# A change to a kernel

A Trainium2 kernel in Tile. Each change is traced through the code before it is run; then its result is given, and at the end why.

## The inputs

From the reference program:

~~~python
kernel_name = 'mk_flamingo_gated_d1_seqx_r4_21e41c'
~~~

The reference program's inputs, by name, type and shape:

~~~text
x: float32 [8, 256, 512]
ctx_2048: float32 [8, 256, 512]
g_xattn: float32 [1]
g_ffn: float32 [1]
L0_ffn_norm_w: float32 [512]
L0_ffn_gate_w: float32 [16, 512]
L0_ffn_gate_b: float32 [16]
L0_ffn_w1: float32 [16, 1024, 512]
L0_ffn_b1: float32 [16, 1024]
L0_ffn_w2: float32 [16, 512, 512]
L0_ffn_b2: float32 [16, 512]
~~~

## The kernel

This version passes the check below. Parts that the changes do not touch are left out, as marked.

~~~python
from contextlib import ExitStack
import concourse.bass as bass
import concourse.tile as tile
from concourse import mybir
from concourse.bass import ts
from concourse.masks import make_identity
from concourse._compat import with_exitstack
F32 = mybir.dt.float32
I32 = mybir.dt.int32
U32 = mybir.dt.uint32
AF = mybir.ActivationFunctionType
ALU = mybir.AluOpType
AX = mybir.AxisListType
PSUM = bass.MemoryType.PSUM
P = 128
ALPHA = 1.702
# ... lines 17 to 25 stand in the diff
    tc: tile.TileContext,
    x: bass.AP,
    kv: bass.AP,
    g_xattn: bass.AP,
    g_ffn: bass.AP,
    norm_w: bass.AP,
    gate_w: bass.AP,
    gate_b: bass.AP,
    w1: bass.AP,
    b1: bass.AP,
    w2: bass.AP,
    b2: bass.AP,
    out: bass.AP,
):
    nc = tc.nc
    B, D, N = x.shape
    E, _, HC, _, I = w1.shape
    H = N
    IC = I // P
    DC = D // P
    NCH = N // P
# ... lines 47 to 56 stand in the diff
    one = ctx.enter_context(tc.tile_pool(name="one", bufs=1))
    ps_h = ctx.enter_context(tc.tile_pool(name="ps_h", bufs=4, space=PSUM))
    ps_y = ctx.enter_context(tc.tile_pool(name="ps_y", bufs=2, space=PSUM))
# ... lines 60 to 70 stand in the diff
    nc.scalar.dma_start(out=gf_raw, in_=g_ffn.partition_broadcast(P))
    nw = const.tile([P, HC], F32, name="nw")
    nc.scalar.dma_start(out=nw, in_=norm_w)
    gw = const.tile([P, HC, E], F32, name="gw")
# ... lines 75 to 81 stand in the diff
    make_identity(nc, ident)
    ones = const.tile([P, P], F32, name="ones")
    nc.gpsimd.memset(ones, 1.0)
    ahead = const.tile([P, P], F32, name="ahead")
    nc.gpsimd.affine_select(
        out=ahead,
        in_=ones,
        pattern=[[1, P]],
        compare_op=ALU.is_gt,
        fill=0.0,
        base=0,
        channel_multiplier=-1,
    )
    eps = const.tile([P, 1], F32, name="eps")
    nc.gpsimd.memset(eps, EPS)
    eps2 = const.tile([P, 1], F32, name="eps2")
    nc.gpsimd.memset(eps2, EPS * EPS)
    upto = const.tile([P, P], F32, name="upto")
    nc.gpsimd.iota(
        upto, [[1, P]], base=0, channel_multiplier=0,
        allow_small_or_imprecise_dtypes=True,
    )
    part = const.tile([P, 1], F32, name="part")
    nc.gpsimd.iota(
        part, [[0, 1]], base=0, channel_multiplier=1,
        allow_small_or_imprecise_dtypes=True,
    )
    tok = const.tile([P, NT], F32, name="tok")
    nc.gpsimd.iota(
# ... lines 111 to 141 stand in the diff
    for h in range(2):
        nc.gpsimd.dma_start(
            out=table.rearrange("(h p r) c -> h p (r c)", h=2, p=P)[h], in_=empty
        )
    gx = const.tile([P, 1], F32, name="gx")
    nc.scalar.activation(gx, gx_raw, AF.Tanh)
    gf = const.tile([P, 1], F32, name="gf")
    nc.scalar.activation(gf, gf_raw, AF.Tanh)
    taken = [
        const.tile([P, DC, E], F32, name=f"taken{b}") for b in range(B + 1)
    ]
    nc.gpsimd.memset(taken[0], 0.0)
# ... lines 154 to 180 stand in the diff
            xs[b] = ap.tile([P, DC, N], F32, tag="x", name=f"xs{b}", bufs=4)
            nc.sync.dma_start(
                out=xs[b], in_=x[b].rearrange("(c p) n -> p c n", p=P)
            )
            kvs[b] = ap.tile([P, DC, N], F32, tag="kv", name=f"kv{b}", bufs=3)
            nc.sync.dma_start(
                out=kvs[b], in_=kv[b].rearrange("(c p) n -> p c n", p=P)
# ... lines 188 to 201 stand in the diff
                st = ap.tile([P, 6], F32, tag="st", name=f"st{kind}_{b}_{c}", bufs=3)
                nc.vector.bn_stats(st, xs[b][:, c, :])
                nc.vector.bn_aggr(mv[:, c, :], st)
            return mv
        def first_norm(b):
            mv = stats(b, 1)
            sd = ap.tile([P, DC], F32, tag="sd1", name=f"sd1_{b}")
            nc.scalar.activation(sd, mv[:, :, 1], AF.Sqrt, bias=eps)
            rs = ap.tile([P, DC], F32, tag="rs1", name=f"rs1_{b}")
            nc.vector.reciprocal(rs, sd)
            q = ap.tile([P, DC, N], F32, tag="q", name=f"q{b}")
            for c in range(DC):
                nc.vector.tensor_scalar(
                    q[:, c, :],
                    xs[b][:, c, :],
                    mv[:, c, 0:1],
                    rs[:, c : c + 1],
                    ALU.subtract,
                    ALU.mult,
                )
            return q
        def scores(b, q):
            kvT = ap.tile([P, NCH, D], F32, tag="kvT", name=f"kvT{b}")
            for n0 in range(0, NCH, 2):
                pt = ps_t.tile([P, 2, D], F32, tag="t", name=f"pkv{b}_{n0}")
                for k in range(2):
                    for c in range(DC):
                        nc.tensor.transpose(
                            pt[:, k, ts(c, P)], kvs[b][:, c, ts(n0 + k, P)], ident
                        )
                nc.scalar.copy(kvT[:, n0 : n0 + 2, :], pt)
            sc = ap.tile([P, NCH, N], F32, tag="sc", name=f"sc{b}")
            for n in range(NCH):
                ps = ps_h.tile([P, N], F32, tag="h", name=f"psc{b}_{n}")
                for c in range(DC):
                    nc.tensor.matmul(
                        ps,
                        q[:, c, ts(n, P)],
                        kvs[b][:, c, :],
                        start=(c == 0),
                        stop=(c == DC - 1),
                    )
                nc.scalar.activation(sc[:, n, :], ps, AF.Sigmoid, scale=D**-0.5)
            return kvT, sc
        def attend(b, kvT, sc):
            for c in range(DC):
                po = ps_y.tile([P, N], F32, tag="y", name=f"pav{b}_{c}")
                for n in range(NCH):
                    nc.tensor.matmul(
                        po,
                        kvT[:, n, ts(c, P)],
                        sc[:, n, :],
                        start=(n == 0),
                        stop=(n == NCH - 1),
                    )
                nc.vector.scalar_tensor_tensor(
                    xs[b][:, c, :], po, gx, xs[b][:, c, :], ALU.mult, ALU.add
                )
        us, lgs = {}, {}
        def second_norm(b):
            mv = stats(b, 2)
            sd = ap.tile([P, 2, DC], F32, tag="sd2", name=f"sd2_{b}")
            nc.scalar.activation(sd[:, 0, :], mv[:, :, 1], AF.Sqrt, bias=eps)
            nc.scalar.activation(
                sd[:, 1, :], mv[:, :, 1], AF.Sqrt, bias=eps2, scale=1.0 + EPS
            )
            rs = ap.tile([P, 2, DC], F32, tag="rs2", name=f"rs2_{b}")
            nc.vector.reciprocal(rs, sd)
            mr = ap.tile([P, 2, DC], F32, tag="mr", name=f"mr_{b}")
            nc.vector.scalar_tensor_tensor(
                mr,
                mv[:, :, 0].unsqueeze(1).to_broadcast([P, 2, DC]),
                -1.0,
                rs,
                ALU.mult,
                ALU.mult,
            )
            us[b] = ap.tile([P, DC, H], F32, tag="u", name=f"u{b}")
            for c in range(DC):
                nc.scalar.activation(
# ... lines 282 to 284 left out
                    bias=mr[:, 1, c : c + 1],
                    scale=rs[:, 1, c : c + 1],
                )
                nc.sync.dma_start(
                    out=t_rows[ts(b * DC + c, P), :], in_=us[b][:, c, :]
                )
            ss = ap.tile([P, 2, DC], F32, tag="ss", name=f"ss{b}")
            nc.vector.tensor_scalar(ss[:, 0, :], rs[:, 0, :], gf, 1.0, ALU.mult, ALU.add)
            nc.vector.tensor_scalar(ss[:, 1, :], mr[:, 0, :], gf, None, ALU.mult)
            for c in range(DC):
                nc.scalar.activation(
# ... lines 296 to 298 left out
                    bias=ss[:, 1, c : c + 1],
                    scale=ss[:, 0, c : c + 1],
                )
                nc.scalar.dma_start(
                    out=out_rows[ts(b * DC + c, P), :], in_=xs[b][:, c, :]
                )
        def logits(b):
            tT = ap.tile([P, HC, D], F32, tag="tT", name=f"tT{b}", bufs=1)
            for c in range(DC):
                pt = ps_t.tile([P, HC, P], F32, tag="t", name=f"ptT{b}_{c}")
                for k in range(HC):
                    nc.tensor.transpose(pt[:, k, :], us[b][:, c, ts(k, P)], ident)
                nc.vector.tensor_tensor(
                    tT[:, :, ts(c, P)],
                    pt,
                    nw.unsqueeze(2).to_broadcast([P, HC, P]),
                    ALU.mult,
                )
            pl = ps_y.tile([E, D], F32, tag="y", name=f"pl{b}")
            for k in range(HC):
                nc.tensor.matmul(
                    pl, gw[:, k, :], tT[:, k, :], start=(k == 0), stop=(k == HC - 1)
                )
            lT = ap.tile([E, D], F32, tag="lT", name=f"lT{b}")
            nc.vector.tensor_scalar(lT, pl, gbc, None, ALU.add)
            plt = ps_t.tile([P, DC, E], F32, tag="t", name=f"plt{b}")
            for c in range(DC):
                nc.tensor.transpose(plt[:, c, :], lT[:, ts(c, P)], ident[0:E, 0:E])
# ... lines 327 to 329 left out
        def pick(b):
            lg = lgs.pop(b)
            top = ap.tile([P, DC, 8], F32, tag="top", name=f"top{b}")
            idx = ap.tile([P, DC, 8], U32, tag="idx", name=f"idx{b}")
            for c in range(DC):
                nc.vector.max(top[:, c, :], lg[:, c, :])
                nc.vector.max_index(idx[:, c, :], top[:, c, :], lg[:, c, :])
            idf = ap.tile([P, DC, K], F32, tag="idf", name=f"idf{b}")
            nc.vector.tensor_copy(idf, idx[:, :, 0:K])
            sel = ap.tile([P, DC, K, E], F32, tag="sel", name=f"sel{b}")
            nc.vector.tensor_tensor(
                sel,
                upto[:, 0:E].unsqueeze(1).unsqueeze(1).to_broadcast([P, DC, K, E]),
                idf.unsqueeze(3).to_broadcast([P, DC, K, E]),
                ALU.is_equal,
            )
            mask = ap.tile([P, DC, E], F32, tag="mask", name=f"mask{b}")
            nc.vector.tensor_reduce(
                mask, sel.rearrange("p c k e -> p c e k"), AX.X, ALU.add
            )
            nc.vector.tensor_tensor(
                taken[b][:, 1, :], taken[b][:, 0, :], mask[:, 0, :], ALU.add
            )
            nc.vector.tensor_tensor(
                taken[b + 1][:, 0, :], taken[b][:, 1, :], mask[:, 1, :], ALU.add
            )
            picks[b] = top, sel, mask
        def place(b):
            top, sel, mask = picks.pop(b)
            pp = ps_y.tile([P, DC, E], F32, tag="y", name=f"pp{b}")
            nc.tensor.matmul(pp, ahead, mask, start=True, stop=False)
            nc.tensor.matmul(pp, ones, taken[b], start=False, stop=True)
            pe = ap.tile([P, DC, E], F32, tag="pe", name=f"pe{b}")
            nc.vector.tensor_tensor(
                pe, pp, ebase.unsqueeze(1).to_broadcast([P, DC, E]), ALU.add
            )
            ws = ap.tile([P, DC, K, E], F32, tag="ws", name=f"ws{b}")
            nc.vector.tensor_tensor(
                ws, sel, pe.unsqueeze(2).to_broadcast([P, DC, K, E]), ALU.mult
            )
            slot = ap.tile([P, DC * K], F32, tag="slot", name=f"slot{b}")
            nc.vector.tensor_reduce(
                slot, ws.rearrange("p c k e -> p (c k) e"), AX.X, ALU.add
            )
            sloti = ap.tile([P, DC * K], I32, tag="sloti", name=f"sloti{b}", bufs=B)
            nc.vector.tensor_copy(sloti, slot)
            ex = ap.tile([P, DC, K], F32, tag="ex", name=f"ex{b}")
            nc.vector.tensor_tensor(
                ex,
                top[:, :, 0:K],
                top[:, :, 0:1].to_broadcast([P, DC, K]),
                ALU.subtract,
            )
            nc.scalar.activation(ex, ex, AF.Exp)
            sm = ap.tile([P, DC], F32, tag="sm", name=f"sm{b}")
            nc.vector.tensor_reduce(sm, ex, AX.X, ALU.add)
            nc.vector.reciprocal(sm, sm)
            pair = ap.tile([P, DC, K, 2], F32, tag="pair", name=f"pair{b}", bufs=B)
            nc.vector.scalar_tensor_tensor(
                pair[:, :, :, 1],
                ex,
                gf,
                sm.unsqueeze(2).to_broadcast([P, DC, K]),
                ALU.mult,
                ALU.mult,
            )
            nc.vector.tensor_copy(
                pair[:, :, :, 0],
                tok[:, ts(b, DC)].unsqueeze(2).to_broadcast([P, DC, K]),
            )
            for c in range(DC):
                for k in range(K):
                    j = c * K + k
                    put = nc.gpsimd.indirect_dma_start(
                        out=table,
                        out_offset=bass.IndirectOffsetOnAxis(
                            ap=sloti[:, j : j + 1], axis=0
                        ),
                        in_=pair[:, c, k, :],
                        in_offset=None,
                    )
                    for other in puts:
                        tc.declare_no_dep(
                            put.ins, other.ins, reason="each slot is written once"
                        )
                    puts.append(put)
        puts = []
        made, held = {}, {}
        made[0] = first_norm(0)
        for b in range(B):
            if b + 2 < B:
# ... lines 421 to 428 stand in the diff
            if b > 2:
                place(b - 3)
            if b > 0:
                attend(b - 1, *held.pop(b - 1))
                second_norm(b - 1)
            if b > 1:
                logits(b - 2)
                pick(b - 2)
        place(B - 3)
        attend(B - 1, *held.pop(B - 1))
        second_norm(B - 1)
        logits(B - 2)
        pick(B - 2)
        place(B - 2)
        logits(B - 1)
        pick(B - 1)
# ... lines 445 to 457 stand in the diff
    held_tiles = {
        tag: [pool.tile(shape, F32, name=f"{tag}{i}") for i in range(n)]
# ... lines 460 to 466 stand in the diff
    ]
    held_tiles["t"] = [
        ps_t.tile([P, HC, P], F32, tag="t", name=f"pt{i}") for i in range(2)
    ]
# ... lines 471 to 757 stand in the diff
    "g_xattn",
    "g_ffn",
    "L0_ffn_norm_w",
    "L0_ffn_gate_w",
    "L0_ffn_gate_b",
    "L0_ffn_w1",
    "L0_ffn_b1",
    "L0_ffn_w2",
    "L0_ffn_b2",
]
def _laid_out(name, a):
    if name == "L0_ffn_norm_w":
        return a.reshape(-1, P).T
    if name == "L0_ffn_gate_w":
        return a.reshape(a.shape[0], -1, P).transpose(2, 1, 0)
    if name == "L0_ffn_w1":
        e, o, h = a.shape
        return a.reshape(e, o // 2, 2, h // P, P).transpose(0, 4, 3, 2, 1)
    if name == "L0_ffn_b1":
        e, o = a.shape
        return a.reshape(e, o // 2 // P, P, 2).transpose(2, 0, 3, 1)
    if name == "L0_ffn_w2":
        e, d, i = a.shape
        return a.reshape(e, d, i // P, P).transpose(0, 3, 2, 1)
    return a
def kernel(**inputs):
    import numpy as _np
    import concourse.bacc as _bacc
    import concourse.tile as _tile
    from concourse import mybir as _mybir
    from concourse.bass_utils import run_bass_kernel_spmd as _run
    nc = _bacc.Bacc("TRN2", target_bir_lowering=False, num_devices=1)
    arrays, args = {}, []
    for name in _INS:
        a = _np.ascontiguousarray(_laid_out(name, _np.asarray(inputs[name])))
        arrays[f"in_{name}_dram"] = a
        args.append(
            nc.dram_tensor(
                f"in_{name}_dram", a.shape, _mybir.dt.from_np(a.dtype), kind="ExternalInput"
            ).ap()
        )
    shape = inputs["x"].shape
    o = nc.dram_tensor("out_0_dram", shape, F32, kind="ExternalOutput").ap()
    with _tile.TileContext(nc) as tc:
        kernel_body(tc, *args, o)
    r = _run(nc, [arrays], core_ids=[0])
    return r.results[0]["out_0_dram"]
~~~

## The check

Each version is built for the chip and then run in the instruction-level simulator with its race detector on. The run must end, and the outputs must be finite and agree with the reference within bounds. A version can fail by a data race, a semaphore race, a deadlock, NaN or inf, wrong values, a read of memory that it has not written, or a refusal by the build. The simulator fills memory that was never written with NaN and refuses most reads of bytes that still belong to an earlier tile. Tile gives a tile its slot at its first write; tiles of one tag take their slots in the order in which the code first writes them, while other ready work may be reordered; a deadlock over slots is found when the kernel is built. The race detector takes semaphore waits and drains, with what follows from them, as order. Queue order serves between TensorE's matmuls and transposes, except in the row-tile case below; on another engine it does not order a compute instruction's write after an earlier compute instruction's read, whatever the distance. It also counts as data races, when nothing orders them, two engines on one PSUM bank and 32-partition quadrant, reads included; two matmuls from different row tiles of one tiling mode into one bank and quadrant; and two Pool instructions in which different Q7 cores both read or both write the same 16 partitions, the cores being counted from each operand's start partition. A wait on an engine's compute instruction covers its earlier compute instructions. Most reads of SBUF or PSUM bytes last written under another tensor's name are refused, padding included.

## Change 1, to the kernel above

~~~diff
--- before.py
+++ after.py
@@ -17,9 +17,7 @@
 LIMIT = 7.0
 EPS = 1e-5
 TOP_K = 4
-GELU_TOP = 6.9999529
 SLOTS = 3
-REASON = "the experts of blocks and slots are ordered by their numbers"
 @with_exitstack
 def kernel_body(
     ctx: ExitStack,
@@ -47,10 +45,9 @@
     NT = B * DC
     T = NT * P
     K = TOP_K
-    MAXB = T * K // P + E
-    ROWS = E * NT + 2
-    SURE = T * K // P
-    assert MAXB <= P
+    R = 4
+    GRAIN = 32
+    ROWS = E * NT
     out_rows = out.rearrange("b d n -> (b d) n")
     const = ctx.enter_context(tc.tile_pool(name="const", bufs=1))
     ring = ctx.enter_context(tc.tile_pool(name="ring", bufs=1))
@@ -60,11 +57,9 @@
     ps_t = ctx.enter_context(tc.tile_pool(name="ps_t", bufs=2, space=PSUM))
     t_rows = tc.dram_tile([T, H], F32, name="t_rows")
     table = tc.dram_tile([ROWS * P, 2], F32, name="table")
-    bias_rows = tc.dram_tile([E, 3, I], F32, name="bias_rows")
     w1r = ring.tile([P, SLOTS, HC, 2, I], F32, name="w1r")
     w2r = ring.tile([P, SLOTS, IC, H], F32, name="w2r")
-    br = ring.tile([P, SLOTS, 3, I], F32, name="br")
-    assert H == I
+    br = ring.tile([P, SLOTS, H], F32, name="br")
     gx_raw = const.tile([P, 1], F32, name="gx_raw")
     gf_raw = const.tile([P, 1], F32, name="gf_raw")
     nc.scalar.dma_start(out=gx_raw, in_=g_xattn.partition_broadcast(P))
@@ -75,7 +70,6 @@
     nc.scalar.dma_start(out=gw, in_=gate_w)
     b1s = const.tile([P, E, 2, IC], F32, name="b1s")
     nc.scalar.dma_start(out=b1s, in_=b1)
-    nc.scalar.dma_start(out=bias_rows[:, 2, :], in_=b2)
     gbc = const.tile([E, 1], F32, name="gbc")
     nc.scalar.dma_start(out=gbc, in_=gate_b.unsqueeze(1))
     ident = const.tile([P, P], F32, name="ident")
@@ -111,31 +105,22 @@
         tok, [[P, NT]], base=0, channel_multiplier=1,
         allow_small_or_imprecise_dtypes=True,
     )
-    steps = const.tile([P, NT - 1], F32, name="steps")
+    groups = const.tile([P, P // NT - 1], F32, name="groups")
     nc.gpsimd.iota(
-        steps, [[P, NT - 1]], base=P, channel_multiplier=0,
+        groups, [[NT, P // NT - 1]], base=NT, channel_multiplier=0,
         allow_small_or_imprecise_dtypes=True,
     )
-    laps = const.tile([P, E // SLOTS], F32, name="laps")
-    nc.gpsimd.iota(
-        laps, [[SLOTS, E // SLOTS]], base=SLOTS, channel_multiplier=0,
-        allow_small_or_imprecise_dtypes=True,
-    )
+    nc.vector.tensor_scalar(groups, groups, part, None, ALU.is_le)
+    ahead_of = const.tile([P, 1], F32, name="ahead_of")
+    nc.vector.tensor_reduce(ahead_of, groups, AX.X, ALU.add)
+    nc.vector.scalar_tensor_tensor(
+        ahead_of, ahead_of, -float(NT), part, ALU.mult, ALU.add
+    )
+    nc.vector.tensor_scalar(ahead_of, ahead_of, float(P), None, ALU.mult)
     ebase = const.tile([P, E], F32, name="ebase")
     nc.gpsimd.iota(
         ebase, [[T, E]], base=0, channel_multiplier=0,
         allow_small_or_imprecise_dtypes=True,
-    )
-    upper = const.tile([P, E, E], F32, name="upper")
-    nc.gpsimd.memset(upper, 1.0)
-    nc.gpsimd.affine_select(
-        out=upper,
-        in_=upper,
-        pattern=[[1, E], [-1, E]],
-        compare_op=ALU.is_ge,
-        fill=0.0,
-        base=0,
-        channel_multiplier=0,
     )
     empty = const.tile([P, ROWS], F32, name="empty")
     nc.gpsimd.memset(empty, 0.0)
@@ -154,27 +139,11 @@
     nc.vector.tensor_scalar(
         b1s[:, :, 1, :], b1s[:, :, 1, :], 1.0, None, ALU.add
     )
-    def load_hidden(e, slot, **kw):
-        return nc.sync.dma_start(
-            out=w1r[:, bass.ds(slot, 1)],
-            in_=w1[bass.ds(e, 1)].rearrange("o p c s i -> p o c s i"),
-            **kw,
-        )
-    def load_output(e, slot, **kw):
-        return [
-            nc.sync.dma_start(
-                out=w2r[:, bass.ds(slot, 1)],
-                in_=w2[bass.ds(e, 1)].rearrange("o p c h -> p o c h"),
-                **kw,
-            ),
-            nc.sync.dma_start(
-                out=br[:, bass.ds(slot, 1)].rearrange("p o s i -> p (o s i)"),
-                in_=bias_rows[bass.ds(e, 1)]
-                .rearrange("o s i -> (o s i)")
-                .partition_broadcast(P),
-                **kw,
-            ),
-        ]
+    def load_hidden(e):
+        nc.sync.dma_start(out=w1r[:, e % SLOTS], in_=w1[e])
+    def load_output(e):
+        nc.sync.dma_start(out=w2r[:, e % SLOTS], in_=w2[e])
+        nc.sync.dma_start(out=br[:, e % SLOTS], in_=b2[e].partition_broadcast(P))
     with tc.tile_pool(name="att", bufs=2) as ap:
         xs, kvs = {}, {}
         def load(b):
@@ -188,14 +157,6 @@
             )
         load(0)
         load(1)
-        pb1 = ps_t.tile([P, P], F32, tag="t", name="pb1")
-        nc.tensor.transpose(pb1, b1s.rearrange("p e s c -> p (e s c)"), ident)
-        b1t = ap.tile([P, P], F32, tag="b1t", name="b1t", bufs=1)
-        nc.vector.tensor_copy(b1t, pb1)
-        nc.sync.dma_start(
-            out=bias_rows[:, 0:2, :].rearrange("e s (c i) -> e (s c) i", i=P),
-            in_=b1t,
-        )
         def stats(b, kind):
             mv = ap.tile([P, DC, 2], F32, tag=f"mv{kind}", name=f"mv{kind}_{b}", bufs=3)
             for c in range(DC):
@@ -421,8 +382,8 @@
                 load(b + 2)
             if b == 2:
                 for e in range(SLOTS):
-                    load_hidden(e, e)
-                    load_output(e, e)
+                    load_hidden(e)
+                    load_output(e)
             held[b] = scores(b, made.pop(b))
             if b + 1 < B:
                 made[b + 1] = first_norm(b + 1)
@@ -445,13 +406,12 @@
         place(B - 1)
     moe = ctx.enter_context(tc.tile_pool(name="moe", bufs=1))
     turns_of = {
-        "xg": (moe, [P, H], 3),
-        "xT": (moe, [P, HC, P], 2),
-        "ga": (moe, [P, I], 2),
-        "gl": (moe, [P, I], 2),
-        "v": (moe, [P, I], 2),
-        "act": (moe, [P, I], 2),
-        "aT": (moe, [P, IC, P], 2),
+        "xg": (moe, [P, H], R),
+        "xT": (moe, [P, HC, R * P], 1),
+        "act": (moe, [P, IC, R * P], 1),
+        "ga": (moe, [P, R * P], 2),
+        "gl": (moe, [P, R * P], 2),
+        "v": (moe, [P, R * P], 2),
         "yb": (moe, [P, H], 2),
         "yo": (moe, [P, H], 3),
     }
@@ -460,7 +420,7 @@
         for tag, (pool, shape, n) in turns_of.items()
     }
     held_tiles["h"] = [
-        ps_h.tile([P, I], F32, tag="h", name=f"ph{i}") for i in range(4)
+        ps_h.tile([P, R * P], F32, tag="h", name=f"ph{i}") for i in range(4)
     ]
     held_tiles["y"] = [
         ps_y.tile([P, H], F32, tag="y", name=f"py{i}") for i in range(2)
@@ -471,287 +431,228 @@
     def buf(tag, b):
         tiles = held_tiles[tag]
         return tiles[b % len(tiles)]
+    nc.gpsimd.memset(buf("xT", 0), 0.0)
+    nc.gpsimd.memset(buf("act", 0), 0.0)
     def small(name, *shape, dtype=F32):
         return one.tile(list(shape), dtype, name=name)
     pcnt = ps_y.tile([P, E], F32, tag="y", name="pcnt")
     nc.tensor.matmul(pcnt, ones, taken[B][:, 0, :], start=True, stop=True)
-    cnt = small("cnt", P, E)
-    nc.vector.tensor_copy(cnt, pcnt)
-    over = small("over", P, E, NT - 1)
+    cnti = small("cnti", P, E, dtype=I32)
+    nc.vector.tensor_copy(cnti[0:1], pcnt[0:1])
+    HB = E * NT // P
+    wide = small("wide", P, HB, P // NT, NT)
+    nc.vector.tensor_copy(
+        wide,
+        taken[B][:, 0, :]
+        .rearrange("p (h e) -> p h e", h=HB)
+        .unsqueeze(3)
+        .to_broadcast([P, HB, P // NT, NT]),
+    )
+    pw = ps_y.tile([P, HB], F32, tag="y", name="pw")
+    for h in range(HB):
+        nc.tensor.matmul(
+            pw[:, h : h + 1],
+            wide[:, h].rearrange("p e b -> p (e b)"),
+            ones[:, 0:1],
+            start=True,
+            stop=True,
+        )
+    lim = small("lim", P, HB)
+    nc.vector.tensor_scalar(lim, pw, ahead_of, None, ALU.subtract)
+    full = small("full", P, HB, P)
     nc.vector.tensor_tensor(
-        over,
-        cnt.unsqueeze(2).to_broadcast([P, E, NT - 1]),
-        steps.unsqueeze(1).to_broadcast([P, E, NT - 1]),
-        ALU.is_gt,
-    )
-    nb = small("nb", P, E)
-    nc.vector.tensor_reduce(nb, over, AX.X, ALU.add)
-    nc.vector.tensor_scalar(nb, nb, 1.0, None, ALU.add)
-    run = small("run", P, E, E)
-    nc.vector.tensor_tensor(
-        run, upper, nb.unsqueeze(1).to_broadcast([P, E, E]), ALU.mult
-    )
-    ends = small("ends", P, E)
-    nc.vector.tensor_reduce(ends, run, AX.X, ALU.add)
-    past = small("past", P, MAXB, E)
-    nc.vector.tensor_tensor(
-        past[0:1],
-        ends[0:1].unsqueeze(1).to_broadcast([1, MAXB, E]),
-        upto[0:1, 0:MAXB].unsqueeze(2).to_broadcast([1, MAXB, E]),
-        ALU.is_le,
-    )
-    erow = small("erow", P, MAXB)
-    nc.vector.tensor_reduce(erow[0:1], past[0:1], AX.X, ALU.add)
-    nc.vector.tensor_scalar(erow[0:1], erow[0:1], float(E - 1), None, ALU.min)
-    meta = small("meta", P, 4, MAXB, dtype=I32)
-    rowf = small("rowf", P, 3, MAXB)
-    turns = small("turns", P, MAXB)
-    whole = small("whole", P, MAXB, E // SLOTS)
-    nc.vector.tensor_tensor(
-        whole[0:1],
-        erow[0:1].unsqueeze(2).to_broadcast([1, MAXB, E // SLOTS]),
-        laps[0:1].unsqueeze(1).to_broadcast([1, MAXB, E // SLOTS]),
-        ALU.is_ge,
-    )
-    nc.vector.tensor_reduce(turns[0:1], whole[0:1], AX.X, ALU.add)
+        full,
+        upto.unsqueeze(1).to_broadcast([P, HB, P]),
+        lim.unsqueeze(2).to_broadcast([P, HB, P]),
+        ALU.is_lt,
+    )
+    got = small("got", P, HB, P, 2)
+    nc.sync.dma_start(
+        out=got.rearrange("p h s c -> p h (s c)"),
+        in_=table.rearrange("(h p s) c -> p h (s c)", h=HB, p=P),
+    )
+    ids = small("ids", P, HB, P)
     nc.vector.scalar_tensor_tensor(
-        turns[0:1], turns[0:1], -float(SLOTS), erow[0:1], ALU.mult, ALU.add
-    )
-    nc.vector.tensor_copy(meta[0:1, 0, :], turns[0:1])
-    nc.vector.memset(meta[0:1, 1:4, 0:1], 0)
-    nc.vector.tensor_tensor(
-        rowf[0:1, 0, 1:MAXB], erow[0:1, 1:MAXB], erow[0:1, 0 : MAXB - 1], ALU.is_gt
-    )
-    nc.vector.scalar_tensor_tensor(
-        rowf[0:1, 1, 1:MAXB],
-        erow[0:1, 0 : MAXB - 1],
-        float(E - SLOTS) - 0.5,
-        rowf[0:1, 0, 1:MAXB],
-        ALU.is_lt,
-        ALU.mult,
-    )
+        ids, got[:, :, :, 0], -float(T), full, ALU.add, ALU.mult
+    )
+    gts = small("gts", P, HB, P)
+    nc.vector.tensor_tensor(gts, got[:, :, :, 1], full, ALU.mult)
+    pid = ps_t.tile([P, 2, HB * P], F32, tag="t", name="pid")
+    for h in range(HB):
+        nc.tensor.transpose(pid[:, 0, ts(h, P)], ids[:, h], ident)
+    for h in range(HB):
+        nc.tensor.transpose(pid[:, 1, ts(h, P)], gts[:, h], ident)
+    idsG = small("idsG", P, HB * P, dtype=I32)
     nc.vector.tensor_scalar(
-        rowf[0:1, 2, 1:MAXB],
-        erow[0:1, 0 : MAXB - 1],
-        float(SLOTS),
-        float(E - 1),
-        ALU.add,
-        ALU.min,
-    )
-    nc.vector.tensor_copy(meta[0:1, 1:3, 1:MAXB], rowf[0:1, 1:3, 1:MAXB])
-    nc.vector.tensor_copy(meta[0:1, 3, 1:MAXB], meta[0:1, 0, 0 : MAXB - 1])
-    toti = small("toti", P, 1, dtype=I32)
-    nc.vector.tensor_copy(toti[0:1], ends[0:1, E - 1 : E])
-    pb_ = small("pastp", P, E)
-    nc.vector.tensor_scalar(pb_, ends, part, None, ALU.is_le)
-    ecol = small("ecol", P, 1)
-    nc.vector.tensor_reduce(ecol, pb_, AX.X, ALU.add)
-    nc.vector.tensor_tensor(pb_, pb_, nb, ALU.mult)
-    jcol = small("jcol", P, 1)
-    nc.vector.tensor_reduce(jcol, pb_, AX.X, ALU.add)
-    nc.vector.tensor_tensor(jcol, part, jcol, ALU.subtract)
-    mine = small("mine", P, E)
-    nc.vector.tensor_scalar(mine, upto[:, 0:E], ecol, None, ALU.is_equal)
-    lim = small("lim", P, E)
-    nc.vector.tensor_tensor(lim, mine, cnt, ALU.mult)
-    limc = small("limc", P, 1)
-    nc.vector.tensor_reduce(limc, lim, AX.X, ALU.add)
-    nc.vector.scalar_tensor_tensor(limc, jcol, -float(P), limc, ALU.mult, ALU.add)
-    rowc = small("rowc", P, 1)
-    nc.vector.scalar_tensor_tensor(rowc, ecol, float(NT), jcol, ALU.mult, ALU.add)
-    nc.vector.tensor_scalar(rowc, rowc, float(E * NT), None, ALU.min)
-    rowi = small("rowi", P, 1, dtype=I32)
-    nc.vector.tensor_copy(rowi, rowc)
-    got = small("got", P, P, 2)
-    nc.gpsimd.indirect_dma_start(
-        out=got[0:MAXB].rearrange("p s c -> p (s c)"),
-        out_offset=None,
-        in_=table.rearrange("(r s) c -> r (s c)", s=P),
-        in_offset=bass.IndirectOffsetOnAxis(ap=rowi[0:MAXB, :], axis=0),
-    )
-    full = small("full", P, P)
-    nc.vector.tensor_scalar(full[0:MAXB], upto[0:MAXB], limc[0:MAXB], None, ALU.is_lt)
-    ids = small("ids", P, P)
-    nc.vector.scalar_tensor_tensor(
-        ids[0:MAXB], got[0:MAXB, :, 0], -float(T), full[0:MAXB], ALU.add, ALU.mult
-    )
-    gts = small("gts", P, P)
-    nc.vector.tensor_tensor(gts[0:MAXB], got[0:MAXB, :, 1], full[0:MAXB], ALU.mult)
-    pid = ps_t.tile([P, 2, P], F32, tag="t", name="pid")
-    nc.tensor.transpose(pid[:, 0, 0:MAXB], ids[0:MAXB], ident[0:MAXB, 0:MAXB])
-    nc.tensor.transpose(pid[:, 1, 0:MAXB], gts[0:MAXB], ident[0:MAXB, 0:MAXB])
-    idsT = small("idsT", P, MAXB, dtype=I32)
-    nc.vector.tensor_scalar(idsT, pid[:, 0, 0:MAXB], float(T), None, ALU.add)
-    idsG = small("idsG", P, MAXB, dtype=I32)
-    nc.vector.tensor_scalar(
-        idsG, pid[:, 0, 0:MAXB], float(T), float(T - 1), ALU.add, ALU.min
-    )
-    gtsT = small("gtsT", P, MAXB)
-    nc.vector.tensor_copy(gtsT, pid[:, 1, 0:MAXB])
-    pe_at, dve_at, loads = {}, {}, {}
-    def read(engine, r, b, top):
-        return nc.values_load(
-            meta[0:1, r, b : b + 1],
-            engines=[engine],
-            min_val=0,
-            max_val=top,
-            skip_runtime_bounds_check_because="the block table clamps its values",
-        )
-    ET = mybir.EngineType
-    xgs, xTs, acts = {}, {}, {}
-    def fetch(b):
-        xg = buf("xg", b)
+        idsG, pid[:, 0, :], float(T), float(T - 1), ALU.add, ALU.min
+    )
+    idsT = small("idsT", P, HB * P, dtype=I32)
+    nc.vector.tensor_scalar(idsT, pid[:, 0, :], float(T), None, ALU.add)
+    gtsT = small("gtsT", P, HB * P)
+    nc.vector.tensor_copy(gtsT, pid[:, 1, :])
+    def fetch(e, b, k):
+        q = e * NT + b + k
         nc.gpsimd.indirect_dma_start(
-            out=xg,
+            out=buf("xg", k),
             out_offset=None,
             in_=t_rows,
-            in_offset=bass.IndirectOffsetOnAxis(ap=idsG[:, b : b + 1], axis=0),
+            in_offset=bass.IndirectOffsetOnAxis(ap=idsG[:, q : q + 1], axis=0),
         )
-        xgs[b] = xg
-    def turn(b):
-        px = buf("t", 2 * b)
-        xg = xgs.pop(b)
-        for k in range(HC):
-            nc.tensor.transpose(px[:, k, :], xg[:, ts(k, P)], ident)
-        xT = buf("xT", b)
+    def turn(k):
+        px = buf("t", k)
+        xg = buf("xg", k)
+        for h in range(HC):
+            nc.tensor.transpose(px[:, h, :], xg[:, ts(h, P)], ident)
         nc.vector.tensor_tensor(
-            xT, px, nw.unsqueeze(2).to_broadcast([P, HC, P]), ALU.mult
+            buf("xT", 0)[:, :, ts(k, P)],
+            px,
+            nw.unsqueeze(2).to_broadcast([P, HC, P]),
+            ALU.mult,
         )
-        xTs[b] = xT
-    last = {}
-    def loaded(key, b, ins):
-        for earlier in loads.get(key, {}).values():
-            tc.declare_no_dep(ins.ins, earlier.ins, reason=REASON)
-        loads.setdefault(key, {})[b] = ins
-    def behind(key, b, ins):
-        for step, load in loads.get(key, {}).items():
-            if step != b - SLOTS + 1:
-                tc.declare_no_dep(ins.ins, load.ins, reason=REASON)
-        load = loads.get(key, {}).get(b - SLOTS + 1)
-        if load is not None:
-            tc.add_manual_dep(
-                ins.ins,
-                load.ins.name,
-                mybir.DependencyInfo(
-                    mybir.DependencyClass.Sync, mybir.DependencyReason.DATA
-                ),
-                reason=REASON,
-            )
-    def refill_hidden(b):
-        go = read(ET.SP, 1, b, 1)
-        e = read(ET.SP, 2, b, E - 1)
-        s = read(ET.SP, 3, b, SLOTS - 1)
-        loaded("w1", b, load_hidden(e, s, cond=go))
-        last[b] = go, e, s
-    def refill_output(b):
-        go, e, s = last.pop(b)
-        lw, lb = load_output(e, s, cond=go)
-        loaded("w2", b, lw)
-        loaded("b", b, lb)
-    def hidden(b, held):
-        s = read(ET.PE, 0, b, SLOTS - 1)
-        halves = []
-        xT = xTs.pop(b)
-        for h in range(2):
-            ph = buf("h", 2 * b + h)
-            for k in range(HC):
-                m = nc.tensor.matmul(
-                    ph,
-                    xT[:, k, :],
-                    w1r[:, bass.ds(s, 1), k, h, :].rearrange("p o i -> p (o i)"),
-                    start=(k == 0),
-                    stop=(k == HC - 1),
-                )
-                behind("w1", b, m)
-            halves.append(ph)
-            if h == 0 and held:
-                flip(b - 1)
-        d = read(ET.DVE, 0, b, SLOTS - 1)
-        bias = [
-            br[:, bass.ds(d, 1), h, :].rearrange("p o i -> p (o i)") for h in range(3)
-        ]
-        ga = buf("ga", b)
-        behind("b", b, nc.vector.tensor_tensor(ga, halves[0], bias[0], ALU.add))
-        gl = buf("gl", b)
-        nc.scalar.activation(gl, ga, AF.Gelu_apprx_sigmoid)
-        v = buf("v", b)
-        behind("b", b, nc.vector.tensor_tensor(v, halves[1], bias[1], ALU.add))
-        nc.vector.tensor_scalar(v, v, 1.0 + LIMIT, 1.0 - LIMIT, ALU.min, ALU.max)
-        act = buf("act", b)
-        nc.vector.scalar_tensor_tensor(act, gl, GELU_TOP, v, ALU.min, ALU.mult)
-        acts[b] = act, s, bias[2]
-    def flip(b):
-        act, s, bias = acts.pop(b)
-        pa = buf("t", 2 * b + 1)
-        for k in range(IC):
-            nc.tensor.transpose(pa[:, k, :], act[:, ts(k, P)], ident)
-        aT = buf("aT", b)
-        nc.scalar.copy(aT, pa)
-        acts[b] = aT, s, bias
-    def combine(b):
-        aT, s, bias = acts.pop(b)
-        py = buf("y", b)
-        for k in range(IC):
-            m = nc.tensor.matmul(
+    def hidden(e, n):
+        xT, act = buf("xT", 0), buf("act", 0)
+        for i in range(IC):
+            halves = []
+            for h in range(2):
+                ph = buf("h", 2 * i + h)
+                for k in range(HC):
+                    nc.tensor.matmul(
+                        ph[:, 0:n],
+                        w1r[:, e % SLOTS, k, h, ts(i, P)],
+                        xT[:, k, 0:n],
+                        start=(k == 0),
+                        stop=(k == HC - 1),
+                    )
+                halves.append(ph)
+            ga, gl, v = buf("ga", i), buf("gl", i), buf("v", i)
+            nc.vector.tensor_scalar(
+                ga[:, 0:n],
+                halves[0][:, 0:n],
+                b1s[:, e, 0, i : i + 1],
+                LIMIT,
+                ALU.add,
+                ALU.min,
+            )
+            nc.scalar.activation(gl[:, 0:n], ga[:, 0:n], AF.Gelu_apprx_sigmoid)
+            nc.vector.tensor_scalar(
+                v[:, 0:n],
+                halves[1][:, 0:n],
+                b1s[:, e, 1, i : i + 1],
+                1.0 + LIMIT,
+                ALU.add,
+                ALU.min,
+            )
+            nc.vector.scalar_tensor_tensor(
+                act[:, i, 0:n], v[:, 0:n], 1.0 - LIMIT, gl[:, 0:n], ALU.max, ALU.mult
+            )
+    def combine(e, b, k):
+        q = e * NT + b + k
+        py = buf("y", k)
+        act = buf("act", 0)
+        for i in range(IC):
+            nc.tensor.matmul(
                 py,
-                aT[:, k, :],
-                w2r[:, bass.ds(s, 1), k, :].rearrange("p o i -> p (o i)"),
-                start=(k == 0),
-                stop=(k == IC - 1),
-            )
-            behind("w2", b, m)
-        yb = buf("yb", b)
-        behind("b", b, nc.vector.tensor_tensor(yb, py, bias, ALU.add))
-        y = buf("yo", b)
-        nc.scalar.activation(y, yb, AF.Copy, scale=gtsT[:, b : b + 1])
+                act[:, i, ts(k, P)],
+                w2r[:, e % SLOTS, i, :],
+                start=(i == 0),
+                stop=(i == IC - 1),
+            )
+        yb = buf("yb", k)
+        nc.vector.tensor_tensor(yb, py, br[:, e % SLOTS, :], ALU.add)
+        y = buf("yo", k)
+        nc.scalar.activation(y, yb, AF.Copy, scale=gtsT[:, q : q + 1])
         nc.gpsimd.indirect_dma_start(
             out=out_rows,
-            out_offset=bass.IndirectOffsetOnAxis(ap=idsT[:, b : b + 1], axis=0),
+            out_offset=bass.IndirectOffsetOnAxis(ap=idsT[:, q : q + 1], axis=0),
             in_=y,
             in_offset=None,
             compute_op=ALU.add,
             bounds_check=T - 1,
             oob_is_err=False,
         )
+    rows_of = []
+    def by_size(e, b, sizes):
+        if len(sizes) == 1:
+            hidden(e, sizes[0])
+            return
+        half = len(sizes) // 2
+        with tc.If(rows_of[e] > b * P + sizes[half - 1]) as larger:
+            by_size(e, b, sizes[half:])
+        with larger.Else():
+            by_size(e, b, sizes[:half])
+    def some(e, b, k, sure, most, what):
+        while k < min(sure, most):
+            what(k)
+            k += 1
+        if k < most:
+            with tc.If(rows_of[e] > (b + k) * P):
+                what(k)
+                some(e, b, k + 1, 0, most, what)
+    def chunk(e, b, sizes, sure, most, following):
+        if following is not None:
+            e1, b1_, sure1, most1 = following
+            for k in range(most1):
+                fetch(e1, b1_, k)
+        by_size(e, b, sizes)
+        if following is not None:
+            some(e1, b1_, 0, min(sure1, 2), 2, turn)
+        combine(e, b, 0)
+        if following is not None:
+            some(e1, b1_, 2, sure1, most1, turn)
+        some(e, b, 1, sure, most, lambda k: combine(e, b, k))
+    def span(least, most):
+        return list(range(least, most + 1, GRAIN))
+    PLANS = [
+        (4 * P, [(0, span(2 * P, 4 * P), 1, 4)]),
+        (5 * P, [(0, [2 * P], 2, 2), (2, span(2 * P + GRAIN, 3 * P), 3, 3)]),
+        (6 * P, [(0, [3 * P], 3, 3), (3, span(2 * P + GRAIN, 3 * P), 3, 3)]),
+        (8 * P, [(0, [4 * P], 4, 4), (4, span(2 * P + GRAIN, 4 * P), 3, 4)]),
+        (
+            12 * P,
+            [(0, [4 * P], 4, 4), (4, [4 * P], 4, 4), (8, [2 * P, 4 * P], 1, 4)],
+        ),
+        (
+            16 * P,
+            [(b, [4 * P], 4, 4) for b in (0, 4, 8)] + [(12, [4 * P], 1, 4)],
+        ),
+    ]
+    assert PLANS[-1][0] == T
+    def expert(e, plans):
+        most, chunks = plans[0]
+        if len(plans) > 1:
+            with tc.If(rows_of[e] > most) as larger:
+                expert(e, plans[1:])
+            with larger.Else():
+                expert(e, plans[:1])
+            return
+        for n, (b, sizes, sure, blocks) in enumerate(chunks):
+            if n + 1 < len(chunks):
+                b1_, _, sure1, blocks1 = chunks[n + 1]
+                following = e, b1_, sure1, blocks1
+            elif e + 1 < E:
+                following = e + 1, 0, 1, R
+            else:
+                following = None
+            chunk(e, b, sizes, sure, blocks, following)
     with tc.manual_schedule():
-        used = nc.values_load(
-            toti[0:1, 0:1],
-            min_val=SURE,
-            max_val=MAXB,
-            skip_runtime_bounds_check_because="the block table clamps its values",
-        )
-        def step(b):
-            if b + 2 < MAXB:
-                fetch(b + 2)
-            if b > 0:
-                refill_hidden(b)
-            hidden(b, b > 0)
-            if b + 1 < MAXB:
-                turn(b + 1)
-            if b > 0:
-                combine(b - 1)
-                refill_output(b)
-        def end(b):
-            flip(b)
-            combine(b)
-        def rest(b):
-            if b == MAXB:
-                end(b - 1)
-                return
-            kept = dict(acts)
-            with tc.If(used > b) as more:
-                step(b)
-                rest(b + 1)
-            acts.clear()
-            acts.update(kept)
-            with more.Else():
-                end(b - 1)
-        fetch(0)
-        fetch(1)
-        turn(0)
-        for b in range(SURE):
-            step(b)
-        rest(SURE)
+        for e in range(E):
+            rows_of.append(
+                nc.values_load(
+                    cnti[0:1, e : e + 1],
+                    min_val=0,
+                    max_val=T,
+                    skip_runtime_bounds_check_because="a row goes to an expert once",
+                )
+            )
+        for k in range(R):
+            fetch(0, 0, k)
+        for k in range(R):
+            turn(k)
+        for e in range(E):
+            expert(e, PLANS)
+            if e + SLOTS < E:
+                load_hidden(e + SLOTS)
+                load_output(e + SLOTS)
 _INS = [
     "x",
     "ctx_2048",
~~~

### Trace

**Step 1, the hunks.**
- Constants: `GELU_TOP` and `REASON` go. `R = 4`, `GRAIN = 32` and `ROWS = E * NT` arrive.
- `bias_rows` goes. `br` shrinks to `[P, SLOTS, H]`.
- `groups` and `ahead_of` replace `steps`, `laps` and `upper`.
- Loads become static: slot `e % SLOTS`, with `b2[e]` broadcast into `br`.
- `pb1`/`b1t` go.
- Moe tiles: `xg` x4, one `xT`, one `act` `[P, IC, 512]`, and row buffers `[P, 512]`. PSUM `h` tiles are `[P, 512]`.
- New: memsets of `xT` and `act`, `cnti`, `wide`, `pw`, `lim`, `full`, a plain `got` load, and `pid` `[P,2,HB*P]`.
- The body becomes experts with nested `tc.If` over row counts.

**Step 2, shapes.** `assert PLANS[-1][0] == T` gives NT = 16 and T = 2048. `taken[b][:, 1, :]` as the last column gives DC = 2, so B = 8. The old transpose of `b1s` to `[P, P]` needs E*2*IC = 128. With N = H = I = 512, HC = IC = 4 and E = 16; these fit the one-bank `[P,HC,P]` tiles. HB = 2, P//NT = 8 and HB*8 = 16 = E.

**Step 3, table size.** ROWS = 256. The clearing DMA views `(h p r) c`: 32768/2/128 = 128 r, times 2 = 256 floats, equal to `empty [P, ROWS]`. All rows are written. `ebase` is e*2048 and the largest slot is 32767, in range. The two spare rows served only the clamp `float(E * NT)`, which is gone.

**Step 4, limits.** `groups` holds 16, 32 .. 112. `is_le` against `part` counts floor(p/16), so `ahead_of` = (p mod 16)*128. Trips: p=0 gives 0, p=17 gives 128, p=127 gives 1920. `wide[:, h]` column m repeats expert h*8 + m//16, and the matmul with `ones[:, 0:1]` sums over partitions, so `pw[m,h]` is that expert's count. Table row h*128+p is e*16+j with e = h*8+p//16 and j = p%16, so `lim` = cnt - 128j. Does the second `start=True` spoil column 0? The Trainium skill's PSUM page says `first_mm` clears bits, not data, over the bank. Each column is one finished group, so column 0 keeps its sum.

**Step 5, `got`.** The view `(h p s) c -> p h (s c)` puts row (h,p) at partition p. The load moved from Pool to SP. What orders it after the scatters? `declare_no_dep` names only pairs of `puts`. The read of `table` is a new accessor without such a call, so Tile's RAW edges from the scatters remain.

**Step 6, ids.** (got-2048)*full is transposed. `pid` is 2*256 fp32 = 2048 bytes, one bank. Adding 2048 gives the token, or 2048 for an empty place. `idsG` is clamped to 2047. `idsT` keeps 2048, which `bounds_check=T - 1` with `oob_is_err=False` drops. `pid[:, 0, ts(h,P)]` column h*128+p equals q = e*16+j, matching `q = e * NT + b + k`; the largest is 15*16+12+3 = 255, in range. Gates outside `full` are 0.

**Step 7, hidden.** lhsT `w1r[:, slot, k, h, ts(i,P)]` is [128,128] and rhs is `xT[:, k, 0:n]` with n <= 512, one bank. The output is i by token, so `b1s[:, e, 0, i]` is a correct per-partition bias; its layout `transpose(2, 0, 3, 1)` gives [P,E,2,IC]. Is clamping before the gelu equal to clamping after? At 7 the sigmoid gelu gives 7*sigmoid(11.914), about 6.99995, the old `GELU_TOP`. The function rises for positive input and stays below that elsewhere, so the results agree. The linear half has its +1 in `b1s`, min 8, max -6, as before.

**Step 8, combine.** lhsT `act[:, i, ts(k,P)]` has i on partitions and `w2r` has i on partitions. The output is tokens by H, and `br` is a row broadcast, as needed.

**Step 9, plans.** Rows 0..512: n in 256..512. Rows 513..640: chunk 0 n=256, then 1..128 rows beyond 512, so rows-256 is in (256,384], with sizes 288..384. Rows to 768: rows-384 is in (256,384]. Rows to 1024: rows-512 is in (256,512], `sure` 3. Rows to 1536: rows-1024 is in (0,512], with sizes 256 or 512. Rows to 2048: rows-1536 is in (0,512]. `by_size` compares with `b * P + sizes[half - 1]`, so n always covers the rest. `plans[:1]` in Else ends the recursion.

**Step 10, unwritten columns.** Count 0: `hidden` reads 256 columns while only `turn(0)` is sure. Columns 128..255 of `xT` come from the memset or an earlier expert. Combine of block 1 at n=288 reads columns past n only within its 128-wide blocks, and `act` was memset too. All values are finite, and those rows are dropped. NaN is closed by the two memsets.

**Step 11, order of reuse.** `fetch` rewrites xg 0..3 only after the earlier turns of those tiles. `turn` for the next chunk follows `by_size`, and all combines of a chunk precede the next `hidden`, so single `xT` and `act` tiles keep the right contents. `px` uses two banks and `h` uses four. Cross-engine WAR edges are Tile's. Refill of e+3 is issued after `expert(e)`, outside any If, into the slot just used; the first read of the new weights is three experts later.

**Step 12, first writes inside a branch.** `h` and `y` tiles now get slots inside `tc.If`, where the old code wrote them in straight-line steps. Predecessors `psc*`, `pcnt` and `pw` are all read before the loop and need nothing from inside it, so no cycle of slots appears. How the wait for a predecessor is carried into the Else branch is not printed. The final `pcnt`/`pw` reads feed `cnti` and `ids`, which `values_load` and `fetch` need, but the DVE releases are not all dominated by that. This remains a residual risk.

**Step 13, scatter-add.** Rows repeat between experts. The accumulates all write `out_rows` with no `declare_no_dep`, so they stay serialised. One block holds distinct tokens, as a token picks an expert once.

**Step 14, space and registers.** In KiB: ring 48+24+6 = 78, moe 8+8+8+12+4+6 = 46, `one` about 10, far below 208. PSUM is 4+2+2 banks. Sixteen `values_load` on all engines stay live; the register limit is not stated by the Trainium skill.

**Step 15, weighing.** Indexing, plans and initialisation hold. The riskiest new access is `hidden` reading `xT` columns that no `turn` wrote, closed by `nc.gpsimd.memset(buf("xT", 0), 0.0)`. Branch-time slots and register pressure are the remaining doubts. The forecast is that the version will pass.

Verdict before the run: it passes the check (chance of passing: 77 in 100).

### Result

The version passed the check.

## Why change 1 passed

A near version read memory that it had not written, or went out of bounds:

~~~text
RuntimeError: Attempt to read data for sbuf tensor act0_1512 (id: 307) accessed memory that's potentially conflicting with
  - kv6_603 (line 154, id: 136)
~~~

From that version to this one:

~~~diff
--- before.py
+++ after.py
@@ -433,4 +433,5 @@
         return tiles[b % len(tiles)]
     nc.gpsimd.memset(buf("xT", 0), 0.0)
+    nc.gpsimd.memset(buf("act", 0), 0.0)
     def small(name, *shape, dtype=F32):
         return one.tile(list(shape), dtype, name=name)
~~~

The easiest place to break is the partial last block. `hidden` writes `act[:, i, 0:n]`, with n a multiple of 32 from 256. `combine` reads whole blocks, `act[:, i, ts(k, P)]`. With 257 to 288 rows in an expert, n is 288 and the test `rows_of[e] > (b + k) * P` admits block 2, which reads columns 256 to 383. Columns 288 to 383 may not have been written by any earlier expert.

`nc.gpsimd.memset(buf("act", 0), 0.0)` writes all of the tile first. The near version lacks only that line, and its message names `act0` over memory of `kv6`, a tile of the `att` pool that had closed. The reading instruction is not named; it is likely this matmul. The rule is the checker's: it refuses most reads of bytes that still belong to an earlier tile.

Values stay right because a column of `act` feeds only its own output row, and rows past the count carry index 2048, which `bounds_check=T - 1` drops.

On a chip. No chip run of this version is shown, and a pass in the simulator leaves that open.

The trace in hindsight. The forecast was right. Step 10 decided it, by naming the memset of `act`, but two places are off. Step 10 says "Combine of block 1 at n=288 reads columns past n"; block 1 is columns 128 to 255, all below 288, and block 2 (256 to 383) is the one that crosses. Step 15 says the `xT` read is "closed by" its memset; the opening `turn(k)` for k = 0 to 3 already writes all 512 columns before the first `hidden`, so the load-bearing memset is that of `act`. Step 2's N = 512 is printed: `B, D, N = x.shape`, and `x` is float32 [8, 256, 512]. The pass settles, for this check, the doubts of steps 12 and 14 on slots inside branches and on registers.

To carry over. When a tile is written to a runtime-chosen width but read in whole 128-column blocks, compare the smallest written width with the widest read, and find the full-tile write that comes first, even if the extra rows are later dropped.
